# A change to a kernel

A Trainium2 kernel in raw Bass. Each change is traced through the code before it is run; then its result is given, and at the end why.

## The inputs

The reference program's inputs, by name, type and shape:

~~~text
L0_attn_x: float32 [4, 1024, 128]
L0_attn_Wq: float32 [128, 128]
L0_attn_bq: float32 [128]
L0_attn_Wk: float32 [128, 128]
L0_attn_bk: float32 [128]
L0_attn_Wv: float32 [128, 128]
L0_attn_bv: float32 [128]
L0_attn_Wo: float32 [128, 128]
L0_attn_bo: float32 [128]
L0_attn_J_attn: float32 [16, 8, 8]
L0_attn_lambda_attn: float32 []
L0_ffn_centroids: float32 [8, 128]
L0_ffn_gamma: float32 [8, 128]
L0_ffn_beta: float32 [8, 128]
L0_ffn_W1: float32 [8, 512, 128]
L0_ffn_b1: float32 [8, 512]
L0_ffn_W2: float32 [8, 128, 512]
L0_ffn_b2: float32 [8, 128]
L0_c: float32 [4, 128]
L0_wmod: float32 [128, 768]
~~~

## The kernel

This version passes the check below. Parts that the changes do not touch are left out, as marked.

~~~python
import concourse.bass as bass
from concourse import mybir
from contextlib import ExitStack
F32 = mybir.dt.float32
BF16 = mybir.dt.bfloat16
I32 = mybir.dt.int32
ALU = mybir.AluOpType
ACT = mybir.ActivationFunctionType
AX = mybir.AxisListType
B, S, D = 4, 1024, 128
H, HD = 16, 8
E, FF = 8, 512
P = 128
TB = S // P
NT = B * TB
HG = 4
NG = H // HG
GROUPS = B * NG
HALF = 512
EPS = 1e-5
BIG = 1e30
FC = FF // P
BODY_ROWS = (B - 1) * S
PHASES = ((0, (BODY_ROWS + E * (P - 1)) // P, BODY_ROWS + P, 0),
          ((BODY_ROWS + E * (P - 1)) // P, (S + E * (P - 1)) // P, S + P, E * (BODY_ROWS + P)))
SPLIT = PHASES[0][1]
SLOT_TILES = SPLIT + PHASES[1][1]
assert (SPLIT, SLOT_TILES) == (31, 46)
ROW = 2 * HD
TERMS = 6
KROWS = ROW * TERMS
MROWS = KROWS + 3
# ... lines 33 to 36 left out
def build(nc, x, Wq, bq, Wk, bk, Wv, bv, Wo, bo, J, lam, cent, gamma, beta, W1, b1, W2, b2, c, wmod, out):
    ctx = ExitStack()
    with ctx:
        def sb(name, shape, dt=F32):
            return ctx.enter_context(nc.sbuf_tensor(name, shape, dt))
        def sem(name):
            return ctx.enter_context(nc.semaphore(name))
        def dram(name, shape, dt=F32):
            return nc.dram_tensor(name, shape, dt, kind="Internal").ap()
        q_parts = dram("q_parts", [B, H, 3, ROW, S], BF16)
        k_parts = dram("k_parts", [B, H, 3, ROW, S], BF16)
# ... lines 48 to 51 left out
        X = sb("X", [P, NT, D])
        ident = sb("ident", [P, P])
        identb = sb("identb", [P, P], BF16)
# ... lines 55 to 63 stand in the diff
        bv_b = sb("bv_b", [P, D])
        bo_b = sb("bo_b", [P, D])
        silu = sb("silu", [P, 4, B])
        modT = sb("modT", [P, 2, B])
        MB = sb("MB", [P, B, 4, D])
        ga_bo = sb("ga_bo", [P, B, D])
        stat = sb("stat", [P, NT, 6])
        lnt = sb("lnt", [P, 8, NT])
# ... lines 72 to 79 left out
        OT = sb("OT", [P, 2, HALF])
# ... lines 81 to 84 left out
        Aap = arenaA[:, :]
        Bap = arenaB[:, :]
        stacks = Aap[:, 0:16384].bitcast(BF16).rearrange("p (r s h q) -> p r s h q", r=4, s=2, h=HG)
        SQ = lambda r, h: stacks[:, r, 0, h, :]
# ... lines 89 to 95 stand in the diff
        FB = 8192
        xs_halves = [Aap[:, at:at + U * ROWW] for at in (8192, 16384)]
# ... lines 98 to 104 left out
        YS = Aap[:, 13824:14848].rearrange("p (r d) -> p r d", r=U)
        W1C = [Aap[:, at:at + FF] for at in (FB, 14848, 15360)]
# ... lines 107 to 115 stand in the diff
        PAY = Bap[:, 5120:5120 + TB * ROWW].rearrange("p (t w) -> p t w", w=ROWW)
        PAYI = Bap[:, 5120:5120 + TB * ROWW].bitcast(I32).rearrange("p (t w) -> p t w", w=ROWW)
        WOG = sb("WOG", [P, B, D])
        triu = sb("triu", [P, P], BF16)
        onesb = sb("onesb", [P, P], BF16)
        after = sb("after", [P, P], BF16)
        iotai = sb("iotai", [P, 96], I32)
        iota_f = sb("iota_f", [P, 96])
        iota_e, iota_t, iota_n = iota_f[:, 0:E], iota_f[:, 0:SLOT_TILES], iota_f[:, 48:48 + NT + 1]
# ... lines 125 to 129 left out
        base = sb("base", [P, E])
# ... lines 131 to 134 left out
        b1p = sb("b1p", [P, E * FC])
# ... lines 136 to 140 left out
        ts = Bap[:, 1100:1100 + 5 * SPLIT].rearrange("p (k t) -> p k t", k=5)
        PS = ctx.enter_context(nc.psum_tensor("PS", [P, 8, HALF], F32))
# ... lines 143 to 159 stand in the diff
        xs_in = [sem(f"xs_in{k}") for k in range(NX)]
        y_out = [sem(f"y_out{k}") for k in range(U)]
# ... lines 162 to 167 left out
        SB_, EB, MB_ = 3, 4, 2
        CHUNKS = [((0,), 4), ((0, 1, 2, 3), 0), ((1,), 4), ((0, 1), 2), ((2,), 4), ((0, 1), 3), ((3,), 4), ((2, 3), 2),
# ... lines 170 to 172 left out
        NM = len(CHUNKS)
# ... lines 174 to 177 left out
        chunk_cols = lambda k: len(CHUNKS[k][0]) * (CHUNKS[k][1] + 1) * P
        SEQ = [("m", 1, k) for k in range(EARLY, NM)] + [("m", 2, 0), ("m", 2, 1), ("T", 1, 0)] + \
# ... lines 180 to 186 stand in the diff
        LEAD = -1400
        NEWTON = 3
        MOMENTS = 6 + 3 * NEWTON
        root = lambda name, n0, at, n1=MOMENTS: tuple((at + (n - n0) // 2, "D", (name, n)) for n in range(n0, n1))
        ATT = 6
        POST_AT = {0: ((24, "D", "denominators"),),
# ... lines 193 to 196 left out
                      root("root_h", 0, ATT + 22, 6) + ((ATT + 25, "R", "S"),),
                   3: tuple(it for n in range(6) for it in ((n, "D", ("best", n)), (n, "D", ("root_h", 6 + n)))) +
# ... lines 199 to 205 stand in the diff
        def item_cost(g, n, kind, k, prep):
            dve, pe_ = (D_COST.get(k, 110), 0) if kind == "D" else R_COST[k] if kind == "R" else P_COST[PREP[k][0]] if kind == "P" else \
# ... lines 208 to 211 left out
        def schedule(prep, post, last):
            groups, n = [], 0
# ... lines 214 to 220 stand in the diff
                cost = [item_cost(g, m, kind, k, prep) for m, (kind, _, k) in enumerate(seq)]
                pace = (sum(SLOT_COST) + sum(c[1] for c in cost)) / max(1, sum(c[0] for c in cost))
                slots, clock, m = [], 0, 0
                for i in range(NU * HG):
                    clock += SLOT_COST[i]
                    while m < len(seq) and (sum(c[0] for c in cost[:m]) * pace <= clock + LEAD or i == NU * HG - 1):
                        clock += cost[m][1]
                        slots.append(i)
                        m += 1
                items = []
                for m, (kind, ahead, k) in enumerate(seq):
                    items.append((n, slots[m], kind, (g + ahead) % NG, ahead, k))
# ... lines 233 to 239 stand in the diff
        N_END = N1 + (B - 2) * PER + BODIES["last"][1]
# ... lines 241 to 257 left out
        TAIL_BANKS = ((0, None), (1, None), (0, 0), (1, 1), (0, 2), (0, 4))
# ... lines 259 to 281 left out
        TENSORS = ((0, q_parts, 0), (2, k_parts, HD), (1, k_parts, 0), (3, q_parts, HD))
        PARTS_OUT = 12 * 16
# ... lines 284 to 305 stand in the diff
                sp.wait_ge(max_used, index + 1 + MB_)
# ... lines 307 to 309 left out
            def store_half(b, g, half):
                sp.wait_ge(ot_ok, (b * NG + g) * 2 + half + 2)
                sp.dma_start(o_raw[bass.ds(b, 1), g, :, half * HALF:(half + 1) * HALF].rearrange("a p q -> (a p) q"),
                             OT[:, half, :]).then_inc(ot_out[half], 16)
            def prepared(b):
                sp.wait_ge(stored, b + 1)
                sp.sem_inc(sp_turn, 1)
# ... lines 317 to 337 stand in the diff
            def load_denominators(b):
                for half in range(2):
                    sp.wait_ge(ot_out[half], ((b + 1) * NG + 1) * 16)
                sp.dma_start(DENP[:, :], by_head(b)[:, HD, :].rearrange("k (t q) -> k t q", t=TB)).then_inc(den_in, 16)
            def store_reciprocals(b):
                sp.wait_ge(den_ok, b + 1)
                sp.dma_start(r_den[bass.ds(b, 1), :, :].rearrange("a h (t q) -> (a h t) q", t=TB), DENP[:, :]).then_inc(rden_out, 16)
# ... lines 345 to 427 left out
        def _(pool):
# ... lines 429 to 431 left out
            g.memset(mask[:, :], 0.0)
# ... lines 433 to 439 stand in the diff
            g.iota(token[:, :], [[P, NT]], base=0, channel_multiplier=1)
            g.memset(pad_row[:, 0:3 * D], 0.0)
            g.iota(pad_row[:, 3 * D:3 * D + 1].bitcast(I32), [[0, 1]], base=B * S, channel_multiplier=1).then_inc(pool_chain, 1)
# ... lines 443 to 448 stand in the diff
                            pattern=[[1, P]], channel_multiplier=-1)
# ... lines 450 to 499 stand in the diff
                xb = X[:, bass.ds(b * TB, TB), :]
                g.tensor_tensor(xb, xb, ga_bo[:, bass.ds(b, 1), :].to_broadcast([P, TB, D]), ALU.add).then_inc(res_ok, 1)
            def split_batch(b):
                for n, (k, dst, off) in enumerate(TENSORS):
                    split(b, n, split_ok)
                    pool.wait_ge(split_ok, b * 4 + n - 3)
# ... lines 506 to 538 left out
            def send_rows(b):
# ... lines 540 to 542 left out
                pool.wait_ge(sorted_out, (b + 1) * TB * 16)
# ... lines 544 to 549 stand in the diff
                split_batch(b)
# ... lines 551 to 553 left out
            for n in TILES:
                pool.wait_ge(ys_ok, n + 1)
# ... lines 556 to 565 left out
        @block.scalar
# ... lines 567 to 584 stand in the diff
            for half in range(2):
                act.sem_inc(ot_out[half], 16)
            def tanh_q(b):
                act.wait_ge(q32_ok, b + 1)
                if not (isinstance(b, int) and b == 0):
                    act.wait_ge(stored, b)
# ... lines 591 to 608 left out
            def act_steps(body):
                steps = {}
# ... lines 611 to 614 left out
                if body != "first":
                    g = BEST_IN[body]
                    steps[g, min(NU - 1, unit_of(body, g, "D", ("best", 0)))] = [(3, sigmoid, -1)]
# ... lines 618 to 628 stand in the diff
            def evacuate(b, g, half):
                act.wait_ge(pv_ok, (b * NG + g) * NU + max(u for u in HALF_END if HALF_END[u] == half) + 1 + EB)
                act.wait_ge(ot_out[half], (b * NG + g + 1) * 16)
                a.activation(OT[:, half, :], PS[:, 7, :], ACT.Copy).then_inc(ot_ok, 1)
            def attention(b, body):
                steps = act_steps(body)
# ... lines 635 to 694 left out
        def _(pe):
            t_ = nc.tensor
# ... lines 697 to 717 stand in the diff
                if what == "X":
# ... lines 719 to 726 left out
                elif what == "V":
                    for t in range(4):
                        n = half * 4 + t
                        last = mm(PS[:, bank, t * P:(t + 1) * P], HT[:, n * P:(n + 1) * P], wT[:, 2, :], start=(t == 0),
# ... lines 731 to 736 stand in the diff
            def after_attention(b, step, bank):
                half = int(step[1]) if len(step) > 1 else 0
                if step[0] == "O":
                    if half == 0:
                        pe.wait_ge(at_ok, b + 1)
                    for t in range(4):
                        n = half * 4 + t
                        last = mm(PS[:, bank, t * P:(t + 1) * P], AT[:, n * P:(n + 1) * P],
                                  WOG[:, bass.ds(b, 1), :].rearrange("p a d -> p (a d)"), start=(t == 0), stop=True,
                                  skip_group_check=True)
                elif step[0] == "H":
                    if half == 0:
                        pe.wait_ge(h2_ok, b + 1)
                    for t in range(4):
                        last = t_.transpose(PS[:, bank, t * P:(t + 1) * P], H2[:, half * 4 + t, :], ident[:, :])
# ... lines 752 to 758 stand in the diff
                    mm(PS[:, bank, 0:TB * E], triu[:, :], ohb[:, :], start=True, stop=True, skip_group_check=True)
                    for k in range(1, TB):
                        mm(PS[:, bank, k * E:TB * E], onesb[:, :], ohb[:, 0:(TB - k) * E], start=False, stop=True,
                           skip_group_check=True)
# ... lines 763 to 765 left out
            def maximum(kind, g, k, free, bank, loads, group):
# ... lines 767 to 793 left out
                last.then_inc(max_ps, 1)
            def turn_weights(k):
# ... lines 796 to 812 stand in the diff
                qc, kb = UNITS[u]
                pe.wait_ge(exp_ok, ((b * NG + g) * NU + u + 1) * HG + SB_)
                if kb == 0:
                    pe.wait_ge(ot_ok, (b * NG + g) * 2 + qc + 1)
                off = max(0, kb - 4 * qc) * P
                for h in range(HG):
                    last = mm(PS[32 * h:32 * h + VW, 7, off:HALF],
# ... lines 820 to 827 stand in the diff
                    gi = b * NG + g
                    todo = BODIES[body][0][g]
                    for u, (qc, kb) in enumerate(UNITS):
# ... lines 831 to 837 stand in the diff
                            pe.wait_ge(exp_ok, gi * NU * HG + n + 1)
                            bank = PS[:, 4 + n % SB_, :]
                            last = mm(bank[:, off:HALF], SK(g, h)[0:MROWS, kb * P:(kb + 1) * P],
                                      SQ(g, h)[0:MROWS, qc * HALF + off:(qc + 1) * HALF], start=True, stop=True, skip_group_check=True)
                            if u in DIAG:
                                last = mm(bank[:, off:off + P], identb[:, :], after[:, :], start=False, stop=True,
                                          skip_group_check=True)
# ... lines 845 to 912 left out
        def _(dve):
            v = nc.vector
            count = [0]
            def link(ins):
                count[0] += 1
                ins.then_inc(dve_chain, 1)
                dve.wait_ge(dve_chain, count[0])
            def tt(o, a, b_, op):
                return v.tensor_tensor(o, a, b_, op)
            def moment_step(n, L, st):
                if n == 0:
                    tt(L(0), st[:, :, 1], st[:, :, 4], ALU.add)
                    tt(L(2), st[:, :, 2], st[:, :, 5], ALU.add)
                    return tt(L(1), st[:, :, 1], st[:, :, 4], ALU.subtract)
                if n == 1:
                    v.tensor_scalar(L(0), L(0), 0.5, None, ALU.mult)
                    return tt(L(3), L(1), L(1), ALU.mult)
                if n == 2:
                    return v.scalar_tensor_tensor(L(4), L(3), D / 4.0, L(2), ALU.mult, ALU.add)
                if n == 3:
                    return v.tensor_scalar(L(5), L(4), 1.0 / D, EPS, ALU.mult, ALU.add)
                if n == 4:
                    return v.tensor_scalar(L(6).bitcast(I32), L(5).bitcast(I32), 1, None, ALU.logical_shift_right)
                if n == 5:
                    return v.tensor_scalar(L(7).bitcast(I32), L(6).bitcast(I32), -1.0, float(0x5f3759df), ALU.mult, ALU.add)
                if n % 3 == 0:
                    return v.scalar_tensor_tensor(L(6), L(7), -0.5, L(7), ALU.mult, ALU.mult)
                if n % 3 == 1:
                    return tt(L(6), L(6), L(5), ALU.mult)
                return v.scalar_tensor_tensor(L(7), L(6), 1.5, L(7), ALU.add, ALU.mult)
            def normed(o, src, n):
                return v.tensor_scalar(o, src[:, bass.ds(n, 1), :].rearrange("p a d -> p (a d)"), lnt[:, 0, bass.ds(n, 1)],
# ... lines 945 to 983 stand in the diff
                    link(v.tensor_scalar(sign, gate, 0.0, 2.0, ALU.is_ge, ALU.mult))
                    v.scalar_tensor_tensor(size, gate, -1.0, gate, ALU.mult, ALU.max)
                    link(v.tensor_scalar(sign, sign, 1.0, None, ALU.subtract))
                    link(v.scalar_tensor_tensor(gate, size, 0.25, sign, ALU.max, ALU.mult))
                tt(WOG[:, :, :], MB[:, :, 0, :], wT[:, 3:4, :].to_broadcast([P, B, D]), ALU.mult)
                tt(ga_bo[:, :, :], MB[:, :, 0, :], bo_b[:, :].unsqueeze(1).to_broadcast([P, B, D]), ALU.mult).then_inc(mod_ok, 1)
                dve.wait_ge(mod_ok, 1)
# ... lines 991 to 998 left out
            def projected(b, step, bank):
                src = PS[:, bank, :]
                what, half = step[0], int(step[1])
                part = slice(half * HALF, (half + 1) * HALF)
                later = not isinstance(b, int) or b > 0
                if what == "X":
                    v.tensor_scalar(HT[:, part], src, modT[:, 1, bass.ds(b, 1)], modT[:, 0, bass.ds(b, 1)], ALU.mult, ALU.add)\
                        .then_inc(max_used, 1)
# ... lines 1007 to 1013 stand in the diff
                    if later and half == 0:
                        for g in range(NG):
                            dve.wait_ge(stack_in[g], b * 10 * 16)
# ... lines 1017 to 1047 left out
            def only_dve(b, step):
# ... lines 1049 to 1077 left out
                elif step[0] in ("root_x", "root_h"):
                    n = (AT_ROOT_X if step[0] == "root_x" else AT_ROOT_H) + step[1]
                    linked(b, n)
# ... lines 1081 to 1086 stand in the diff
                    dve.wait_ge(slots_ok, b + 1)
                    v.tensor_copy(pad_slot[:, :], base[:, :]).then_inc(pads_ok, 1)
# ... lines 1089 to 1175 left out
            def maximum(kind, place, k, index, bank, group):
# ... lines 1177 to 1213 left out
                if k == NM - 1:
# ... lines 1215 to 1224 left out
                        ins().then_inc(m_split, 1)
                        dve.wait_ge(m_split, group * 3 + step + 1)
# ... lines 1227 to 1249 stand in the diff
                        maximum(kind, place, k, use(body, b, i), BANKS[body][i][0] if kind != "D" else None,
                                b + 1 if kind == "P" else b - 1 if kind in "RD" else b * NG + g + ahead)
# ... lines 1252 to 1319 left out
~~~

## The check

Each version is built for the chip and then run in the instruction-level simulator with its race detector on. The run must end, and the outputs must be finite and agree with the reference within bounds. A version can fail by a data race, a semaphore race, a deadlock, NaN or inf, wrong values, a read of memory that it has not written, or a refusal by the build. The simulator fills memory that was never written with NaN and refuses most reads of bytes that still belong to an earlier tile.

## Change 1, to the kernel above

~~~diff
--- before.py
+++ after.py
@@ -55,9 +55,12 @@
         zero = sb("zero", [P, 1])
         mask = sb("mask", [P, S], BF16)
         wT = sb("wT", [P, 4, D])
-        rows = sb("rows", [64, D])
-        cols = sb("cols", [P, 64])
-        JB = sb("JB", [P, P])
+        rows = sb("rows", [22, D])
+        cols = sb("cols", [P, 22])
+        gamma_c, cent_c, c_c, bq_c, bk_c = (cols[:, a:b] for a, b in ((0, 8), (8, 16), (16, 20), (20, 21), (21, 22)))
+        b1c = sb("b1c", [P, E, FC])
+        Jr = sb("Jr", [P, HD])
+        of_head = sb("of_head", [P, H])
         JL = sb("JL", [P, P])
         lam_c = sb("lam_c", [P, 1])
         bqs = sb("bqs", [P, 1])
@@ -89,7 +92,7 @@
         SK = lambda r, h: stacks[:, r, 1, h, :]
         PT = Aap[:, 16384:24576].rearrange("p (r h q) -> p r h q", r=4, h=HG)
         W1r = Aap[:, 16384:20480].rearrange("p (k d) -> p k d", d=D)
-        W2r = Aap[:, 20480:24576].rearrange("p (k d) -> p k d", d=D)
+        W2r = Aap[:, 20480:24576].rearrange("p (e q c) -> p e c q", e=E, c=FC)
         WTs = Aap[:, 8192:16384]
         W1T = Aap[:, 0:4096]
         W2T = Aap[:, 4096:8192]
@@ -107,9 +110,9 @@
         T32 = Bap[:, 0:5120].rearrange("p (k s) -> p k s", k=5)
         T16 = Bap[:, 5120:11264].bitcast(BF16).rearrange("p (k j s) -> p k j s", k=4, j=3)
         VA = Bap[:, 11264:11264 + TB * H * VW].rearrange("p (g t h w) -> p g t h w", g=NG, t=TB, h=HG)
-        wraw = Bap[:, 9216:9728].rearrange("p (n d) -> p n d", n=4)
-        silu_b = Bap[:, 9728:10240].rearrange("p (b d) -> p b d", b=B)
-        wm = Bap[:, 10240:11008]
+        wraw = Aap[:, 13568:14080].rearrange("p (n d) -> p n d", n=4)
+        silu_b = Aap[:, 13056:13568].rearrange("p (b d) -> p b d", b=B)
+        wm = Aap[:, 12288:13056]
         XN = T32[:, 3, :].rearrange("p (t d) -> p t d", d=D)
         NUM, DEN, AT, H2f = (T32[:, k, :] for k in range(4))
         H2 = H2f.rearrange("p (t d) -> p t d", d=D)
@@ -143,17 +146,17 @@
         ps2 = lambda k: PS[:, k:k + 2, :].rearrange("p a b -> p (a b)")
         (w_in, rows_in, bias_in, j_in, consts_ok, pool_chain, dve_chain, post_chain, cols_ps, cols_ok,
          silu_e, silu_ok, mod_ps, mod_ok, modT_ok, wT_ps, wT_ok, xn_ok, ht_ok, q32_ok, tanh_ok, k32_ok,
-         j32_ok, first_ok, split_step, split_ok, split0_q, split0_step, split0_ok, parts0_out, pool_turn,
+         j32_ok, first_ok, split_step, split_ok, split0_step, split0_ok, pool_turn,
          parts_out, stored, va_ok, max_ps, max_used, dve_turn, m_split, m_parts_ok, m_in, s_ps, exp_ok,
          pv_ok, ot_ok, res_ok, bn_ok, den_in, den_ok, rden_out, num_in, at_ok, h2_ok, h2t_ok, best_ok,
          alpha_t, alpha_ok, pay_ok, oh_ok, slots_ok, pool_step, sorted_out, sent, pads_ok, w1_in, w2_in, w_tr, w_ev, w_out, beta_in, b1_step, b1_ok, w_back,
-         tiles_ok, xsT_ps, xt_ok, w1_ok, h_ps, hr_ok, y_ps, ys_step, ys_ok, sp_turn, pads_out, ones_ok, route_chain, row_max, bias_ok) = [sem(n) for n in (
+         tiles_ok, xsT_ps, xt_ok, w1_ok, h_ps, hr_ok, y_ps, ys_step, ys_ok, sp_turn, pads_out, ones_ok, route_chain, row_max, bias_ok, silu3_ok, mb_ok, r1_ok, mid_ok, parts0_q, parts0_k, b1_in, first_ones) = [sem(n) for n in (
             "w_in rows_in bias_in j_in consts_ok pool_chain dve_chain post_chain cols_ps cols_ok silu_e silu_ok "
             "mod_ps mod_ok modT_ok wT_ps wT_ok xn_ok ht_ok q32_ok tanh_ok k32_ok j32_ok first_ok split_step "
-            "split_ok split0_q split0_step split0_ok parts0_out pool_turn parts_out stored va_ok max_ps "
+            "split_ok split0_step split0_ok pool_turn parts_out stored va_ok max_ps "
             "max_used dve_turn m_split m_parts_ok m_in s_ps exp_ok pv_ok ot_ok res_ok bn_ok den_in den_ok "
             "rden_out num_in at_ok h2_ok h2t_ok best_ok alpha_t alpha_ok pay_ok oh_ok slots_ok pool_step sorted_out sent "
-            "pads_ok w1_in w2_in w_tr w_ev w_out beta_in b1_step b1_ok w_back tiles_ok xsT_ps xt_ok w1_ok h_ps hr_ok y_ps ys_step ys_ok sp_turn pads_out ones_ok route_chain row_max bias_ok").split()]
+            "pads_ok w1_in w2_in w_tr w_ev w_out beta_in b1_step b1_ok w_back tiles_ok xsT_ps xt_ok w1_ok h_ps hr_ok y_ps ys_step ys_ok sp_turn pads_out ones_ok route_chain row_max bias_ok silu3_ok mb_ok r1_ok mid_ok parts0_q parts0_k b1_in first_ones").split()]
         stack_in = [sem(f"stack_in{g}") for g in range(NG)]
         x_in = [sem(f"x_in{b}") for b in range(B)]
         ot_out = [sem(f"ot_out{k}") for k in range(2)]
@@ -180,7 +183,7 @@
               [("m", 2, k) for k in range(2, EARLY)]
         PREP = ("X0", "X1", "Q0", "Q1", "K0", "K1", "V0", "V1", "J0", "J1")
         PREP_AT = tuple(9 + 2 * k for k in range(len(PREP)))
-        FIRST = [("P", 0, k) for k in range(len(PREP))] + [("m", 0, k) for k in range(NM)] + \
+        FIRST = [("P", 0, PREP.index(step)) for step in ("X0", "X1", "Q0", "Q1", "K0", "K1", "J0", "J1", "V0", "V1")] + [("m", 0, k) for k in range(NM)] + \
                 [("m", 1, 0), ("m", 1, 1), ("T", 0, 0)] + [("m", 1, k) for k in range(2, EARLY)]
         SLOT_COST = [70 * (kb >= 4 * qc) + (HALF - max(0, kb - 4 * qc) * P) * 0.87 for qc, kb in UNITS for h in range(HG)]
         POST = ("O0", "O1", "H0", "H1", "S", "C")
@@ -199,7 +202,8 @@
                       root("root_h", 12, 6) + ((8, "D", "norm_h0"), (8, "D", "weigh"), (9, "R", "C"), (10, "D", "norm_h1")) +
                       tuple((11 + n, "D", ("place", n)) for n in range(3))}
         POST_LAST = {0: ((18, "D", "denominators"),), 1: POST_AT[2], 2: POST_AT[3] + ((15, "D", "pads"),), 3: ((0, "D", "table"),)}
-        D_COST = dict(denominators=870, attended=1090, stats_x0=800, stats_x1=800, norm_x0=800, norm_x1=800, scale_h=1090,
+        STATS_AT = {g: ((4, "D", ("stats_b", b_)),) + tuple((5 + n // 2, "D", ("root_b", b_, n)) for n in range(MOMENTS)) for g, b_ in ((1, 2), (2, 3))}
+        D_COST = {("stats_b", b_): 1600 for b_ in (2, 3)} | dict(denominators=870, attended=1090, stats_x0=800, stats_x1=800, norm_x0=800, norm_x1=800, scale_h=1090,
                       shift_h=1090, stats_h0=800, stats_h1=800, norm_h0=800, norm_h1=800, weigh=80)
         R_COST = dict(O0=(580, 872), O1=(580, 872), H0=(580, 548), H1=(580, 548), S=(130, 640), C=(300, 500))
         P_COST = dict(X=(580, 548), Q=(580, 858), K=(580, 858), V=(770, 872), J=(580, 858))
@@ -214,7 +218,7 @@
             for g in range(NG):
                 seq = list(SEQ)
                 extra = [(at, "P", k) for k, at in enumerate(PREP_AT)] if g == 0 and prep else []
-                extra += (POST_LAST if last else POST_AT).get(g, ()) if post else ()
+                extra += post.get(g, ())
                 for at, kind, k in reversed(sorted(extra, key=lambda it: it[0])):
                     seq.insert(min(len(seq), at * len(SEQ) // STEPS), (kind, 0, k))
                 seq = [it for it in seq if not last or g + it[1] < NG]
@@ -233,7 +237,7 @@
                     n += kind != "D"
                 groups.append(items)
             return groups, n
-        BODIES = dict(first=schedule(True, False, False), middle=schedule(True, True, False), last=schedule(False, True, True))
+        BODIES = dict(first=schedule(True, STATS_AT, False), middle=schedule(True, POST_AT, False), last=schedule(False, POST_LAST, True))
         N0 = len(FIRST)
         PER = BODIES["middle"][1]
         N1 = N0 + BODIES["first"][1]
@@ -284,22 +288,32 @@
         @block.sync
         def _(sp):
             sp.dma_start(X[:, 0:TB, :], x[0].rearrange("(t p) d -> p t d", p=P)).then_inc(x_in[0], 16)
-            sp.dma_start(wm[:, :], wmod).then_inc(w_in, 16)
             for n, w in enumerate((Wq, Wk, Wv, Wo)):
                 sp.dma_start(wraw[:, n, :], w).then_inc(w_in, 16)
+            sp.dma_start(wm[:, :], wmod).then_inc(w_in, 16)
+            sp.dma_start(Jr[:, :], J.rearrange("h r c -> (h r) c")).then_inc(j_in, 16)
             for b in range(1, B):
                 sp.dma_start(X[:, b * TB:(b + 1) * TB, :], x[b].rearrange("(t p) d -> p t d", p=P)).then_inc(x_in[b], 16)
-            sp.wait_ge(pool_chain, 1)
-            for h in range(H):
-                sp.dma_start(JB[h * HD:(h + 1) * HD, h * HD:(h + 1) * HD], J[h]).then_inc(j_in, 16)
+            def ones(r):
+                sp.dma_start(stacks[KROWS:MROWS, r, 1, :, :], onesb[0:(MROWS - KROWS) * 32, :]).then_inc(ones_ok, 16)
+            sp.wait_ge(consts_ok, 1)
+            ones(0)
+            ones(1)
+            sp.dma_start(W1r.rearrange("p (e c) d -> p e (c d)", e=E), W1.rearrange("e (p c) d -> p e (c d)", c=FC)).then_inc(w1_in, 16)
+            sp.dma_start(Aap[:, 20480:24576].rearrange("p (e f) -> p e f", e=E), W2.rearrange("e d n -> d e n")).then_inc(w2_in, 16)
             Q_ROWS = ((0, 0, 3), (3, 0, 2), (5, 0, 1))
             K_ROWS = ((0, 0, 1), (1, 0, 1), (2, 0, 1), (3, 1, 1), (4, 1, 1), (5, 2, 1))
+            def load_side(b, g, side):
+                src, terms = ((q_parts, Q_ROWS), (k_parts, K_ROWS))[side]
+                for t, j, n in terms:
+                    sp.dma_start(stacks[t * ROW:(t + n) * ROW, g, side, :, :],
+                                 src[bass.ds(b, 1), g * HG:(g + 1) * HG, j:j + n, :, :].rearrange("a h j r q -> (a j r) h q"))\
+                        .then_inc(stack_in[g], 16)
             def load_group(b, g):
-                for side, src, terms in ((0, q_parts, Q_ROWS), (1, k_parts, K_ROWS)):
-                    for t, j, n in terms:
-                        sp.dma_start(stacks[t * ROW:(t + n) * ROW, g, side, :, :],
-                                     src[bass.ds(b, 1), g * HG:(g + 1) * HG, j:j + n, :, :].rearrange("a h j r q -> (a j r) h q"))\
-                            .then_inc(stack_in[g], 16)
+                load_side(b, g, 0)
+                load_side(b, g, 1)
+                load_values(g)
+            def load_values(g):
                 sp.dma_start(Vs[:, g, :], VA[:, g, :, :, :].rearrange("p t h w -> p (t h w)"))\
                     .then_inc(stack_in[g], 16)
             def send_maxima(g, index):
@@ -317,21 +331,23 @@
                 sp.wait_ge(va_ok, b + 1)
                 sp.sem_inc(sp_turn, 1)
             for n, (k, dst, off) in enumerate(TENSORS):
-                if n:
-                    sp.wait_ge(split0_ok, n)
-                else:
-                    sp.wait_ge(split0_q, 1)
+                sp.wait_ge(split0_ok, n + 1)
                 for j in range(3):
-                    sp.dma_start(dst[0, :, j, off:off + HD, :], T16[:, k, j, :]).then_inc(parts0_out, 16)
-            prepared(0)
-            for g in range(2):
-                load_group(0, g)
+                    sp.dma_start(dst[0, :, j, off:off + HD, :], T16[:, k, j, :]).then_inc((parts0_q, parts0_k)[n in (1, 2)], 16)
+            sp.wait_ge(parts0_k, PARTS_OUT // 2)
+            load_side(0, 0, 1)
+            sp.wait_ge(parts0_q, PARTS_OUT // 2)
+            load_side(0, 0, 0)
+            sp.wait_ge(va_ok, 1)
+            load_values(0)
+            load_group(0, 1)
             for k in range(2):
                 sp.wait_ge(w_ev, 8 * k + 8)
                 sp.dma_start(w_turned[:, k * E * FF:(k + 1) * E * FF], WTs[:, k * E * FF:(k + 1) * E * FF]).then_inc(w_out, 16)
             send_maxima(0, T_FIRST)
             sp.wait_ge(w_out, 32)
             for g in range(2, NG):
+                ones(g)
                 load_group(0, g)
             def by_head(b):
                 return o_raw[bass.ds(b, 1), :, :, :].rearrange("a g (h r) q -> (a g h) r q", h=HG)
@@ -433,7 +449,7 @@
             g.memset(triu[:, :], 1.0)
             g.memset(onesb[:, :], 1.0)
             g.memset(after[:, :], 0.0)
-            g.memset(JB[:, :], 0.0)
+            g.memset(of_head[:, :], 1.0)
             g.iota(iotai[:, 0:48], [[1, 48]], base=0, channel_multiplier=0)
             g.iota(iotai[:, 48:48 + NT + 1], [[P, NT + 1]], base=0, channel_multiplier=0)
             g.iota(iotai[:, 81:82], [[0, 1]], base=0, channel_multiplier=1)
@@ -443,6 +459,8 @@
             pool.wait_ge(pool_chain, 1)
             g.affine_select(out=ident[:, :], in_=ident[:, :], compare_op=ALU.not_equal, fill=1.0, base=0,
                             pattern=[[-1, P]], channel_multiplier=1)
+            g.affine_select(out=of_head[:, :], in_=of_head[:, :], compare_op=ALU.is_ge, fill=0.0, base=0,
+                            pattern=[[-HD, H]], channel_multiplier=1)
             g.affine_select(out=mask[:, S - P:S], in_=mask[:, S - P:S], compare_op=ALU.is_ge, fill=-BIG, base=0,
                             pattern=[[-1, P]], channel_multiplier=1)
             g.affine_select(out=after[:, :], in_=after[:, :], compare_op=ALU.is_ge, fill=-BIG, base=0,
@@ -450,50 +468,46 @@
             g.affine_select(out=triu[:, :], in_=triu[:, :], compare_op=ALU.is_gt, fill=0.0, base=0,
                             pattern=[[1, P]], channel_multiplier=-1).then_inc(pool_chain, 1)
             pool.wait_ge(pool_chain, 2)
+            g.affine_select(out=of_head[:, :], in_=of_head[:, :], compare_op=ALU.is_ge, fill=0.0, base=HD - 1,
+                            pattern=[[HD, H]], channel_multiplier=-1)
             g.tensor_copy(iota_f[:, 0:82], iotai[:, 0:82])
             g.memset(VA.rearrange("p g t h w -> p (g t h) w")[:, :, HD:VW], 1.0).then_inc(pool_chain, 1)
             pool.wait_ge(pool_chain, 3)
             g.tensor_copy(identb[:, :], ident[:, :]).then_inc(consts_ok, 1)
             pool.wait_ge(consts_ok, 1)
-            def ones(r):
-                if r:
-                    pool.wait_ge(ones_ok, r)
-                g.memset(stacks[KROWS:MROWS, r, 1, :, :], 1.0).then_inc(ones_ok, 1)
-            ones(0)
-            ones(1)
-            pool.wait_ge(ones_ok, 2)
             def split(b, n, done_sem):
                 k = TENSORS[n][0]
                 pool.wait_ge(first_ok, b * 4 + n + 1)
                 a = T32[:, k, :]
                 g.tensor_tensor(a, a, T16[:, k, 0, :], ALU.subtract).then_inc(split_step, 1)
-                done = 2 * n if isinstance(b, int) and b == 0 else b * 8 - 6 + 2 * n
+                done = b * 8 - 8 + 2 * n
                 pool.wait_ge(split_step, done + 1)
                 g.tensor_tensor(T16[:, k, 1, :], a, zero[:, 0:1].to_broadcast([P, S]), ALU.add).then_inc(split_step, 1)
                 pool.wait_ge(split_step, done + 2)
                 g.tensor_tensor(T16[:, k, 2, :], a, T16[:, k, 1, :], ALU.subtract).then_inc(done_sem, 1)
-            split(0, 0, split0_q)
-            pool.wait_ge(parts0_out, PARTS_OUT)
+            pool.wait_ge(parts0_q, PARTS_OUT // 2)
+            pool.wait_ge(parts0_k, PARTS_OUT // 2)
             pool.sem_inc(stored, 1)
             def fold_beta():
                 pool.wait_ge(beta_in, 16)
+                pool.wait_ge(b1_in, 16)
                 pool.wait_ge(w_ev, 8)
                 w1 = W1r.rearrange("p (e c) d -> p e c d", c=FC)
                 beta_b = OT[:, :, :].rearrange("p a q -> p (a q)").rearrange("p (e o d) -> p e o d", e=E, o=1).to_broadcast([P, E, FC, D])
-                g.tensor_tensor(w1, w1, beta_b, ALU.mult).then_inc(b1_step, 1)
-                n, half = 1, D // 2
+                done, chunks, half = 0, 4, D // 2
+                for k in range(4):
+                    g.tensor_tensor(w1[:, 2 * k:2 * k + 2], w1[:, 2 * k:2 * k + 2], beta_b[:, 2 * k:2 * k + 2], ALU.mult).then_inc(b1_step, 1)
                 while half:
-                    pool.wait_ge(b1_step, n)
-                    g.tensor_tensor(W1r[:, :, 0:half], W1r[:, :, 0:half], W1r[:, :, half:2 * half], ALU.add).then_inc(b1_step, 1)
-                    n, half = n + 1, half // 2
-                pool.wait_ge(b1_step, n)
-                g.tensor_tensor(b1p[:, :], W1r[:, :, 0], cols[:, 0:E * FC], ALU.add).then_inc(b1_ok, 1)
+                    done += chunks
+                    pool.wait_ge(b1_step, done)
+                    chunks = 2 if half == D // 2 else 1
+                    for k in range(chunks):
+                        part = slice(k * E * FC // chunks, (k + 1) * E * FC // chunks)
+                        g.tensor_tensor(W1r[:, part, 0:half], W1r[:, part, 0:half], W1r[:, part, half:2 * half], ALU.add).then_inc(b1_step, 1)
+                    half //= 2
+                pool.wait_ge(b1_step, done + chunks)
+                g.tensor_tensor(b1p[:, :], W1r[:, :, 0], b1c[:, :, :].rearrange("p e c -> p (e c)"), ALU.add).then_inc(b1_ok, 1)
             fold_beta()
-            pool.wait_ge(b1_ok, 1)
-            pool.wait_ge(w_out, 32)
-            ones(2)
-            ones(3)
-            pool.wait_ge(ones_ok, NG)
             def residual(b):
                 pool.wait_ge(xn_ok, b + 1)
                 pool.sem_inc(pool_turn, 1)
@@ -544,6 +558,7 @@
                 pool.sem_inc(sent, 1)
             pool.sem_inc(sent, 1)
             pool.wait_ge(mod_ok, 1)
+            pool.wait_ge(b1_ok, 1)
             residual(0)
             split_batch(1)
             with pool.Fori(2, B) as b:
@@ -567,18 +582,18 @@
         def _(act):
             a = nc.scalar
             row = lambda v: v.rearrange("(a n) -> a n", a=1)
-            for r0, src in ((0, b1.rearrange("e (c f) -> (e c) f", f=P)), (32, gamma), (40, beta), (48, cent), (56, c),
-                            (60, row(bq)), (61, row(bk))):
+            for r0, src in ((0, gamma), (8, cent), (16, c), (20, row(bq)), (21, row(bk))):
                 act.dma_start(rows[r0:r0 + src.shape[0], :], src).then_inc(rows_in, 16)
             act.dma_start(bv_b[:, :], row(bv).to_broadcast([P, D])).then_inc(bias_in, 16)
             act.dma_start(bo_b[:, :], row(bo).to_broadcast([P, D])).then_inc(bias_in, 16)
             act.dma_start(lam_c[:, :], row(lam).to_broadcast([P, 1])).then_inc(bias_in, 16)
             act.dma_start(b2_b[:, :], row(b2.rearrange("e d -> (e d)")).to_broadcast([P, E * D])).then_inc(bias_in, 16)
+            act.dma_start(b1c[:, :, :], b1.rearrange("e (p c) -> p e c", c=FC)).then_inc(b1_in, 16)
+            act.dma_start(OT[:, :, :].rearrange("p a q -> p (a q)"), row(beta.rearrange("e d -> (e d)")).to_broadcast([P, E * D])).then_inc(beta_in, 16)
             act.wait_ge(cols_ok, 1)
-            a.activation(silu[:, 0, :], cols[:, 56:60], ACT.Exp, scale=-1.0).then_inc(silu_e, 1)
-            act.dma_start(W1r, W1.rearrange("e (c f) d -> f (e c) d", f=P)).then_inc(w1_in, 16)
-            act.dma_start(OT[:, :, :].rearrange("p a q -> p (a q)"), row(beta.rearrange("e d -> (e d)")).to_broadcast([P, E * D])).then_inc(beta_in, 16)
-            act.dma_start(W2r.rearrange("p (e c) f -> p e (c f)", e=E), W2.rearrange("e d n -> d e n")).then_inc(w2_in, 16)
+            a.activation(silu[:, 0, :], c_c, ACT.Exp, scale=-1.0).then_inc(silu_e, 1)
+            act.wait_ge(wT_ps, 1)
+            a.activation(wT[:, :, :].rearrange("p n d -> p (n d)"), PS[:, 1, :], ACT.Copy).then_inc(wT_ok, 1)
             act.wait_ge(modT_ok, 1)
             act.sem_inc(exp_ok, SB_)
             act.sem_inc(ot_ok, 1)
@@ -618,11 +633,15 @@
                 return steps
             for step in (tanh_q, first_q, tanh_k, first_tanh_k, first_k, first_j):
                 step(0)
+            for n in (2, 3):
+                k = TENSORS[n][0]
+                act.wait_ge(r1_ok, n + 1)
+                a.activation(T16[:, k, 1, :], T32[:, k, :], ACT.Copy).then_inc(mid_ok, 1)
             for k in range(16):
                 act.wait_ge(w_tr, k + 1)
                 src, dst = PS[:, 4 + k % 4, :], WTs[:, k * HALF:(k + 1) * HALF]
                 if k < E:
-                    a.activation(dst, src, ACT.Identity, scale=cols[:, 32 + k:33 + k]).then_inc(w_ev, 1)
+                    a.activation(dst, src, ACT.Identity, scale=gamma_c[:, k:k + 1]).then_inc(w_ev, 1)
                 else:
                     a.activation(dst, src, ACT.Copy).then_inc(w_ev, 1)
             act.wait_ge(b1_ok, 1)
@@ -697,21 +716,23 @@
             mm = t_.matmul
             pe.sem_inc(pv_ok, EB)
             pe.wait_ge(consts_ok, 1)
-            pe.wait_ge(rows_in, 7 * 16)
-            t_.transpose(PS[:, 0, 0:62], rows[0:62, :], ident[0:62, 0:62]).then_inc(cols_ps, 1)
+            pe.wait_ge(rows_in, 5 * 16)
+            t_.transpose(PS[:, 0, 0:22], rows[:, :], ident[0:22, 0:22]).then_inc(cols_ps, 1)
             pe.wait_ge(w_in, 5 * 16)
             for n in range(4):
                 last = t_.transpose(PS[:, 1, n * P:(n + 1) * P], wraw[:, n, :], ident[:, :])
             last.then_inc(wT_ps, 1)
-            pe.wait_ge(silu_ok, 1)
+            pe.wait_ge(silu3_ok, 1)
             for k in range(2):
-                mm(PS[:, 2, k * B:(k + 1) * B], wm[:, k * D:(k + 1) * D], silu[:, 3, :], start=(k == 0), stop=True,
-                   skip_group_check=True)
-            for b in range(B):
-                last = mm(PS[:, 4 + b, :], silu_b[:, b, :], wm[:, 2 * D:6 * D], start=True, stop=True)
+                last = mm(PS[:, 2, k * B:(k + 1) * B], wm[:, k * D:(k + 1) * D], silu[:, 3, :], start=(k == 0), stop=True,
+                          skip_group_check=True)
             last.then_inc(mod_ps, 1)
             pe.wait_ge(wT_ok, 1)
-            pe.wait_ge(modT_ok, 1)
+            def modulations():
+                pe.wait_ge(silu_ok, 1)
+                for b in range(B):
+                    last = mm(PS[:, 4 + b, :], silu_b[:, b, :], wm[:, 2 * D:6 * D], start=True, stop=True)
+                last.then_inc(mod_ps, 1)
             def project(b, step, bank):
                 what, half = step[0], int(step[1])
                 part = slice(half * HALF, (half + 1) * HALF)
@@ -731,6 +752,8 @@
                                   stop=True, skip_group_check=True)
                 else:
                     if step == "Q0":
+                        if isinstance(b, int) and b == 0:
+                            pe.wait_ge(modT_ok, 1)
                         pe.wait_ge(ht_ok, b + 1)
                     last = mm(PS[:, bank, :], wT[:, "QK".index(what), :], HT[:, part], start=True, stop=True)
                 last.then_inc(max_ps, 1)
@@ -752,7 +775,7 @@
                 elif step == "S":
                     pe.wait_ge(h2t_ok, b + 1)
                     for t in range(TB):
-                        last = mm(PS[:, bank, t * E:(t + 1) * E], AT[:, t * P:(t + 1) * P], cols[:, 48:56], start=(t == 0),
+                        last = mm(PS[:, bank, t * E:(t + 1) * E], AT[:, t * P:(t + 1) * P], cent_c, start=(t == 0),
                                   stop=True, skip_group_check=True)
                 else:
                     pe.wait_ge(oh_ok, b + 1)
@@ -796,17 +819,19 @@
                 if k % 8 == 0:
                     pe.wait_ge((w1_in, w2_in)[k // 8], 16)
                 if k == 0:
-                    pe.wait_ge(mod_ok, 1)
+                    pe.wait_ge(mb_ok, 1)
                 if k >= 4:
                     pe.wait_ge(w_ev, k - 3)
                 for j in range(4):
-                    last = t_.transpose(PS[:, 4 + k % 4, j * P:(j + 1) * P], (W1r if k < 8 else W2r)[:, k % 8 * 4 + j, :], ident[:, :])
+                    last = t_.transpose(PS[:, 4 + k % 4, j * P:(j + 1) * P], W1r[:, k * 4 + j, :] if k < 8 else W2r[:, k - 8, j, :], ident[:, :])
                 last.then_inc(w_tr, 1)
             turned_weights = 0
             for i, (kind, ahead, k) in enumerate(FIRST):
                 bank, before = FIRST_BANKS[i]
                 maximum(kind, ahead, k, None if before is None else before + 1 + MB_, bank, 0, ahead)
-                for _ in range(4 if i == len(PREP) - 1 else 1 if i >= len(PREP) and turned_weights < 16 else 0):
+                if i == len(PREP) - 1:
+                    modulations()
+                for _ in range(6 if i == len(PREP) - 1 else 1 if i >= len(PREP) and turned_weights < 16 else 0):
                     turn_weights(turned_weights)
                     turned_weights += 1
             def products(b, g, u):
@@ -820,8 +845,9 @@
                               Vs[:, g, (kb * HG + h) * VW:(kb * HG + h + 1) * VW], PT[:, u % EB, h, off:HALF],
                               start=(kb == 0), stop=(u in HALF_END), skip_group_check=True)
                 last.then_inc(pv_ok, 1)
-            pe.wait_ge(ones_ok, 2)
+            pe.wait_ge(ones_ok, 2 * 16)
             pe.wait_ge(w_ev, 16)
+            pe.wait_ge(mod_ok, 1)
             def attention(b, body):
                 trail = []
                 for g in range(NG):
@@ -831,7 +857,7 @@
                         if u == 0:
                             pe.wait_ge(m_in, (gi + 1) * HG * 16)
                             if body == "first" and g == 2:
-                                pe.wait_ge(ones_ok, NG)
+                                pe.wait_ge(ones_ok, NG * 16)
                         off = max(0, kb - 4 * qc) * P
                         for h in range(HG):
                             n = u * HG + h
@@ -945,39 +971,33 @@
                                        lnt[:, 7, bass.ds(n, 1)], ALU.subtract, ALU.mult)
             dve.sem_inc(max_used, MB_)
             v.memset(block_max[:, :, :, :, :], -3e38)
-            dve.wait_ge(consts_ok, 1)
-            v.tensor_scalar(base[:, :], iota_e, float(PHASES[0][2]), None, ALU.mult)
+            def batch_stats(b):
+                dve.wait_ge(x_in[b], 16)
+                for t in range(TB):
+                    last = v.bn_stats(stat[:, b * TB + t, :], X[:, b * TB + t, :])
+                last.then_inc(bn_ok, 1)
+            def batch_root(b, n):
+                if n == 0:
+                    dve.wait_ge(bn_ok, b + 1)
+                link(moment_step(n, lambda k: lnt[:, k, b * TB:(b + 1) * TB], stat[:, b * TB:(b + 1) * TB, :]))
+            batch_stats(0)
+            for n in range(7):
+                batch_root(0, n)
             dve.wait_ge(cols_ps, 1)
-            v.tensor_copy(cols[:, 0:62], PS[:, 0, 0:62]).then_inc(cols_ok, 1)
+            v.tensor_copy(cols[:, :], PS[:, 0, 0:22]).then_inc(cols_ok, 1)
+            for n in range(7, MOMENTS):
+                batch_root(0, n)
             dve.wait_ge(cols_ok, 1)
-            v.tensor_scalar(bqs[:, :], cols[:, 60:61], HD ** -0.5, None, ALU.mult)
+            v.tensor_scalar(bqs[:, :], bq_c, HD ** -0.5, None, ALU.mult)
             dve.wait_ge(silu_e, 1)
             link(v.tensor_scalar(silu[:, 1, :], silu[:, 0, :], 1.0, None, ALU.add))
             link(v.reciprocal(silu[:, 2, :], silu[:, 1, :]))
-            link(tt(silu[:, 3, :], silu[:, 2, :], cols[:, 56:60], ALU.mult))
-            v.tensor_copy(silu_b[:, :, :], silu[:, 3, :].unsqueeze(2).to_broadcast([P, B, P])).then_inc(silu_ok, 1)
-            dve.wait_ge(wT_ps, 1)
-            v.tensor_copy(wT[:, :, :].rearrange("p n d -> p (n d)"), PS[:, 1, :]).then_inc(wT_ok, 1)
-            def statistics(b0, b1, rounds):
-                for b in range(b0, b1):
-                    dve.wait_ge(x_in[b], 16)
-                    for t in range(TB):
-                        last = v.bn_stats(stat[:, b * TB + t, :], X[:, b * TB + t, :])
-                last.then_inc(bn_ok, 1)
-                dve.wait_ge(bn_ok, rounds)
-                for n in range(MOMENTS):
-                    link(moment_step(n, lambda k: lnt[:, k, b0 * TB:b1 * TB], stat[:, b0 * TB:b1 * TB, :]))
-            statistics(0, 1, 1)
-            dve.wait_ge(j_in, H * 16)
-            dve.wait_ge(bias_in, 4 * 16)
-            v.tensor_scalar(JL[:, :], JB[:, :], lam_c[:, :], None, ALU.mult)
-            dve.wait_ge(mod_ps, 1)
-            dve.wait_ge(wT_ok, 1)
-            v.tensor_copy(modT[:, 0, :], PS[:, 2, 0:B])
-            v.tensor_scalar(modT[:, 1, :], PS[:, 2, B:2 * B], 1.0, None, ALU.add).then_inc(modT_ok, 1)
-            dve.wait_ge(modT_ok, 1)
+            tt(silu[:, 3, :], silu[:, 2, :], c_c, ALU.mult).then_inc(silu3_ok, 1)
             def conditioning():
-                link(v.tensor_copy(MB[:, :, :, :].rearrange("p b k d -> p b (k d)"), PS[:, 4:8, :]))
+                dve.wait_ge(mod_ps, 2)
+                v.tensor_copy(MB[:, :, :, :].rearrange("p b k d -> p b (k d)"), PS[:, 4:8, :]).then_inc(mb_ok, 1)
+                dve.wait_ge(mb_ok, 1)
+                v.tensor_scalar(base[:, :], iota_e, float(PHASES[0][2]), None, ALU.mult)
                 v.tensor_scalar(MB[:, :, 2, :], MB[:, :, 2, :], 1.0, None, ALU.add)
                 for k in (0, 3):
                     gate, sign, size = MB[:, :, k, :], ga_bo[:, :, :], WOG[:, :, :]
@@ -1007,7 +1027,7 @@
                 elif what == "Q":
                     v.tensor_scalar(T32[:, 0, part], src, HD ** -0.5, bqs[:, :], ALU.mult, ALU.add).then_inc(max_used, 1)
                 elif what == "K":
-                    v.tensor_scalar(T32[:, 1, part], src, cols[:, 61:62], None, ALU.add).then_inc(max_used, 1)
+                    v.tensor_scalar(T32[:, 1, part], src, bk_c, None, ALU.add).then_inc(max_used, 1)
                 elif what == "J":
                     v.tensor_copy(T32[:, 3, part], src).then_inc(max_used, 1)
                 else:
@@ -1081,6 +1101,10 @@
                     moment_step(step[1], L2, stat2).then_inc(post_chain, 1)
                 elif step[0] == "best":
                     best(b, step[1])
+                elif step[0] == "stats_b":
+                    batch_stats(step[1])
+                elif step[0] == "root_b":
+                    batch_root(step[1], step[2])
                 elif step[0] == "place":
                     place_rows(b, step[1])
                 elif step == "pads":
@@ -1227,23 +1251,61 @@
                     tt(mparts[:, :, 2, :], rest, mparts[:, :, 1, :], ALU.subtract).then_inc(m_parts_ok, 1)
             for t in range(TB):
                 norm_row(0, t)
-            def split0(n):
+            dve.wait_ge(silu3_ok, 1)
+            v.tensor_copy(silu_b[:, :, :], silu[:, 3, :].unsqueeze(2).to_broadcast([P, B, P])).then_inc(silu_ok, 1)
+            dve.wait_ge(j_in, 16)
+            dve.wait_ge(consts_ok, 1)
+            dve.wait_ge(bias_in, 4 * 16)
+            v.scalar_tensor_tensor(JL[:, :].rearrange("p (h c) -> p h c", h=H), Jr[:, :].unsqueeze(1).to_broadcast([P, H, HD]), lam_c[:, :],
+                                   of_head[:, :].unsqueeze(2).to_broadcast([P, H, HD]), ALU.mult, ALU.mult)
+            dve.wait_ge(mod_ps, 1)
+            v.tensor_copy(modT[:, 0, :], PS[:, 2, 0:B])
+            v.tensor_scalar(modT[:, 1, :], PS[:, 2, B:2 * B], 1.0, None, ALU.add).then_inc(modT_ok, 1)
+            dve.wait_ge(modT_ok, 1)
+            def rest0(n):
                 k = TENSORS[n][0]
                 dve.wait_ge(first_ok, n + 1)
-                a = T32[:, k, :]
-                steps = 2 * (n - 1)
-                tt(a, a, T16[:, k, 0, :], ALU.subtract).then_inc(split0_step, 1)
-                dve.wait_ge(split0_step, steps + 1)
-                v.tensor_copy(T16[:, k, 1, :], a).then_inc(split0_step, 1)
-                dve.wait_ge(split0_step, steps + 2)
-                tt(T16[:, k, 2, :], a, T16[:, k, 1, :], ALU.subtract).then_inc(split0_ok, 1)
-            for i, (kind, ahead, k) in enumerate(FIRST):
+                tt(T32[:, k, :], T32[:, k, :], T16[:, k, 0, :], ALU.subtract).then_inc(r1_ok, 1)
+            def middle0(n):
+                k = TENSORS[n][0]
+                dve.wait_ge(r1_ok, n + 1)
+                v.tensor_copy(T16[:, k, 1, :], T32[:, k, :]).then_inc(split0_step, 1)
+            def last0(n):
+                k = TENSORS[n][0]
+                dve.wait_ge(r1_ok, n + 1)
+                if n < 2:
+                    dve.wait_ge(split0_step, n + 1)
+                else:
+                    dve.wait_ge(mid_ok, n - 1)
+                tt(T16[:, k, 2, :], T32[:, k, :], T16[:, k, 1, :], ALU.subtract).then_inc(split0_ok, 1)
+            def first_item(i):
+                kind, ahead, k = FIRST[i]
                 maximum(kind, ahead, k, i, FIRST_BANKS[i][0], ahead)
-                if i == len(PREP) - 1:
-                    for n in range(1, 4):
-                        split0(n)
-                    conditioning()
-                    statistics(1, B, 2)
+            first_item(0)
+            first_item(1)
+            batch_stats(1)
+            for n in range(MOMENTS):
+                if n % 5 == 0:
+                    first_item(2 + n // 5)
+                batch_root(1, n)
+            first_item(5)
+            rest0(0)
+            middle0(0)
+            last0(0)
+            rest0(1)
+            first_item(6)
+            first_item(7)
+            middle0(1)
+            last0(1)
+            rest0(2)
+            rest0(3)
+            last0(2)
+            last0(3)
+            first_item(8)
+            first_item(9)
+            conditioning()
+            for i in range(len(PREP), len(FIRST)):
+                first_item(i)
             def attention(b, body):
                 for g in range(NG):
                     for n, (i, _, kind, place, ahead, k) in enumerate(BODIES[body][0][g]):
~~~

### Trace

1. The hunks in order.
 - Tiles: `rows`/`cols` shrink to 22; `b1c`, `Jr`, `of_head` are added; `JB` goes.
 - `W2r` becomes strided. `wraw`, `silu_b`, `wm` move to arena A 12288..14080.
 - Semaphores: `silu3_ok`, `mb_ok`, `r1_ok`, `mid_ok`, `parts0_q`, `parts0_k`, `b1_in`, `first_ones` come in; `split0_q` and `parts0_out` leave.
 - FIRST does J before V. `STATS_AT` puts statistics for batches 2 and 3 into the first body.
 - SP: `ones` becomes a DMA adding 16 to `ones_ok`; W1/W2 loads move here; loads are split by side.
 - Pool: `of_head` selects, `ones` removed, first split removed, `fold_beta` in chunks.
 - ACT: wT evacuation and the two `mid_ok` copies.
 - PE: `modulations` is delayed; `ones_ok` is waited at 32 and 64.
 - DVE: setup is reordered, `rest0`/`middle0`/`last0` replace `split0`.

2. Do the moved setup tiles collide with WTs (arena A 8192..16384)? ACT writes chunk k at 8192 + 512k, so k = 8 reaches 12288, where `wm` lies, k = 9 and 10 reach `silu_b`, and k = 10 and 11 reach `wraw`. PE reads `wraw`, then `wm` and `silu_b` in `modulations`, before any weight turn. `turn_weights(0)` waits `mb_ok`, which DVE raises after `mod_ps` 2. ACT writes only after `w_tr`. That chain closes it.

3. Is the `of_head` mask right and ordered? The first select keeps p - 8h >= 0 after `pool_chain` 1; the second keeps 7 + 8h - p >= 0 after `pool_chain` 2. Chain value 3 precedes `consts_ok`, and DVE waits `consts_ok`, `j_in` 16 and `bias_in` 64 before writing JL. The block diagonal results.

4. Does `fold_beta` count correctly? Four products make 4. Half 64: done = 4, wait 4, two adds (6). Half 32: done = 6, wait 6, one add (7). The last, half 1: done = 11, wait 11, one add (12). The final wait is 11 + 1 = 12. `w_ev` 8 orders it after the PE reads of W1r. W1 is loaded with f = 4p + c, `b1c` likewise, and W2r picks c with stride 4, so the hidden order agrees on all three. Closed.

5. Could the first splits deadlock? DVE handles items 0..5, then `rest0(0)` on `first_ok` 1 and `rest0(1)` on `first_ok` 2; these come from Q and K items already handled. Items 6 and 7 supply J before `rest0(3)` waits `first_ok` 4. ACT then waits `r1_ok` 3 and 4, raised by `rest0(2)` and `rest0(3)`; DVE waits `mid_ok` 1 and 2 after that. PE's early turns wait `w_ev` 1 and 2, behind those copies and not ahead of them. No cycle appears in the printed lines.

6. Split and parts counts. TENSORS n = 1, 2 give 6 DMAs, 96 on `parts0_k`; n = 0, 3 give 96 on `parts0_q`; PARTS_OUT // 2 is 96. Nothing else increments either. Group loads are 3 + 6 + 1 = 10 DMAs, matching the `b * 10 * 16` wait. Pool's `done = b * 8 - 8 + 2 * n` starts at 0 for b = 1, since batch 0 no longer uses `split_step`. Closed.

7. DVE lost its direct `wT_ok` wait; does `conditioning` read wT early? PE waits `wT_ok` before FIRST, and DVE waits for PE's products before `conditioning`, so the order is transitive. PSUM bank 2 is read for modT while PE runs X0 and X1; their banks stand in lines left out. Statistics: `bn_ok` rises once per batch and waits b + 1, all on DVE; other users, if any, are left out.

8. Shapes and bytes of `ones`: the target is partitions 96..98, 4 × 1024 bf16, or 12288 elements; `onesb[0:96, :]` is 96 × 128 = 12288. SP waits `consts_ok`, so the source is written. The passing denominator load also pairs differently shaped sides. For r = 2, 3 the target lies in WTs, and `sp.wait_ge(w_out, 32)` precedes it.

9. Which increments can meet PE's `pe.wait_ge(ones_ok, 2 * 16)`? SP issues `ones(0)` and `ones(1)`, total 32, then later `ones(2)` and `ones(3)`, total 64, all on the same `ones_ok`. Each DMA raises it in pieces up to 16. No SP line waits on `ones_ok`, so by SP alone `ones(2)` may be issued while `ones(1)` is unfinished. The Trainium skill's DMA page says completion is not FIFO per issuing engine and that two DMAs in flight sharing a semaphore can fill each other's count.

10. Does another chain order PE's wait at 32 before `ones(2)`? Before `ones(2)` SP waits `max_used` for the T item and `w_out` 32, which needs `w_ev` 16. PE places its `ones_ok` wait after the entire FIRST loop. T is followed in FIRST by `("m", 1, k) for k in range(2, EARLY)`, and the 16 weight turns take 6 at item 9 and one for each of items 10..19. So both SP conditions come from PE work issued before the `ones_ok` wait, and neither depends on that wait passing. Nor is a wait for the completion of `ones(0)` or `ones(1)` shown among them: the `m` chunks wait on stack loads, and any wait on `ones_ok` in the omitted PE lines is not shown. So, going by the waits alone, 16 from `ones(0)` plus 16 from `ones(2)` can satisfy 32.

11. The old code ran `ones` on Pool, with `pool.wait_ge(ones_ok, r)` before each next one, and `pool.wait_ge(ones_ok, 2)` before going on. Those waits left with the block. The new semaphore `first_ones` is declared and no printed line increments or waits on it, so it does not separate the first pair from the second.

12. Weighing: the arithmetic, layouts and handshakes of steps 2 to 8 close, apart from hidden bank choices. The ambiguous wait at 32 in step 10 holds on every schedule as an unordered pair, whichever value is reached in practice, and a detector of semaphore order should report it. The forecast is a semaphore race on `ones_ok`.

Verdict before the run: it fails with a semaphore race (chance of passing: 22 in 100).

### Result

The version failed with a semaphore race.

~~~text
SemaphoreRace: SP (I-116) increments semaphore 181:ones_ok from 32 to 48 and is not ordered after PE (I-5821)'s wait for it >= 32, which can be met by SP (I-63) (incremented it to 16), SP (I-64) (incremented it to 32) and also by SP (I-64) (incremented it to 32) and this update: on hardware the wait may pass after either.
~~~

## Trying a fix

Steps 9 to 11 found it: I-63 and I-64 are `ones(0)` and `ones(1)`, the 32-to-48 update I-116 is `ones(2)`, and PE's I-5821 waits for 32. SP must see 32 before `ones(2)`; one wait there keeps every count.

~~~diff
--- before.py
+++ after.py
@@ -347,4 +347,5 @@
             send_maxima(0, T_FIRST)
             sp.wait_ge(w_out, 32)
+            sp.wait_ge(ones_ok, 2 * 16)
             for g in range(2, NG):
                 ones(g)
~~~

With SP past 32, both first transfers have landed in full, so `ones(2)` is ordered after the increments that PE's wait counted; the wait for 64 counts all four. The new wait depends only on transfers already issued, so it adds no cycle. The remaining risk is a fault that this one hid, above all left-out users of `bn_ok`, which now rises four times in place of two, or of the lnt columns. A pass is more likely than not. Chance of passing: 77 in 100.

The patched version passed the check.

The pass confirms that SP's wait at 32 cures the fault; the patched version was not run on a chip. It gives up only issuing `ones(2)`, and what SP issues behind it, while the first pair is unfinished. "SP must see 32 before `ones(2)`" is too strong: a semaphore for the first pair alone, such as the declared, unused `first_ones`, would also separate them. The feared trouble with `bn_ok` did not show.

## Why change 1 failed

The rule: an increment that a wait for at least a count did not count is safe when ordered after that wait, or after the increments it counted. The starting kernel gave the second order through Pool's `pool.wait_ge(ones_ok, 2)`.

Harm on a chip is unclear. The Trainium skill's DMA page says a semaphore write lands after every earlier write from its SDMA engine; if the `w_out` DMAs used all 16 engines, their full count would cover the first pair. The shape of `w_turned` is left out.

The trace in hindsight. The forecast was right. Steps 9 and 10 decided it and hold: one semaphore serves all four transfers, and SP's waits before `ones(2)` do not follow from PE's wait nor, the chip's write order above apart, from the completion of the first pair. Step 10 paired `ones(0)` with `ones(2)`; the message pairs I-64, `ones(1)`, with the same update, which is the same fault. Step 11 added Pool's lost waits and the unused `first_ones`. Steps 5, 7 and 10 rest partly on left-out lines. The patched version adds one wait on SP and leaves the other hunks alone, so its pass showed no further fault in the simulator behind the doubts of steps 7 and 12, bank 2 and `bn_ok` included.

To carry over. When several instructions or DMAs raise one semaphore, check every wait for a partial total: is each increment that it does not count ordered after the wait, or after the increments that it counts? Ask again when the increments move to another engine or to DMAs, since the waits that gave the order may not move with them.
